# A change to a kernel

A Trainium2 kernel in raw Bass. Each change is traced through the code before it is run; then its result is given, and at the end why.

## The inputs

From the reference program:

~~~python
kernel_name = 'mk_gnn_resnorm_d4_gnn_r8_2c6a7d'
~~~

The reference program's inputs, by name, type and shape:

~~~text
x: float32 [12500, 32]
src: int32 [400000]
dst: int32 [400000]
edge_attr_2: float32 [400000, 2]
edge_attr_3: float32 [400000, 3]
edge_attr_5: float32 [400000, 5]
edge_weight: float32 [400000]
edge_weight1: float32 [400000, 1]
L0_gnn_W: float32 [6, 8, 8]
L1_gnn_weight: float32 [4, 4, 32, 32]
L2_gnn_g: float32 [32, 96]
L2_gnn_mu: float32 [3, 2]
L2_gnn_sigma: float32 [3, 2]
L2_gnn_root: float32 [32, 32]
L2_gnn_bias: float32 [32]
L3_gnn_w1: float32 [1, 64]
L3_gnn_b1: float32 [64]
L3_gnn_w2: float32 [64, 384]
L3_gnn_b2: float32 [384]
~~~

## The kernel

This version passes the check below. Parts that the changes do not touch are left out, as marked.

~~~python
import concourse.bass as bass
from concourse import mybir
from contextlib import ExitStack
import math
F32 = mybir.dt.float32
I32 = mybir.dt.int32
U32 = mybir.dt.uint32
BF16 = mybir.dt.bfloat16
ALU = mybir.AluOpType
ACT = mybir.ActivationFunctionType
AX = mybir.AxisListType
N, E = 12500, 400000
P = 128
TP = E // P
NP, NJ = 125, 100
T = 25
# ... lines 17 to 45 left out
class Count:
    def __init__(self, h):
        self.h, self.n, self.i, self.per, self.first = h, 0, None, 0, 0
# ... lines 49 to 51 left out
    def now(self):
        return self.n if self.i is None else self.i * self.per + self.n
    def enter(self, i, per):
        self.i, self.per, self.first = i, per, self.n
# ... lines 56 to 58 left out
def gnn_kernel(nc, x, src, dst, ea2, ea3, ea5, ew, ew1, W0, W1, G2, MU, SG, ROOT, BIAS, w1, b1, w2, b2, out):
    ctx = ExitStack()
    with ctx:
# ... lines 62 to 67 left out
        def sem(name):
            if name not in sems:
                sems[name] = ctx.enter_context(nc.semaphore("m_" + name))
            return sems[name]
        scan_d = dram("scan", [E, 32])
        T0_d = dram("t0", [N, 128])
        X1_d = dram("x1", [N, 32])
        inj_d = dram("inj", [E + N, 32])
        T2_d = dram("t2", [N, 96])
        T3_d = dram("t3", [N, 32])
        pay_d = dram("pay", [P * NT1, 33])
# ... lines 79 to 88 left out
        endi = sb("endi", [P, NJ], U32)
        endb = sb("endb", [P, 32], U32)
        cross = sb("cross", [P, 4])
        begi = sb("begi", [P, NJ], U32)
        d0i = sb("d0i", [P, 1], I32)
# ... lines 94 to 102 left out
        fe = sb("fe", [P, 1], U32)
        tails = sb("tails", [P, 32])
        frow = sb("frow", [P, 32])
# ... lines 106 to 135 left out
        def barrier(e, name):
            n = barriers[name] = barriers.get(name, 0) + 1
            e.drain().then_inc(sem("bar"), 1)
            e.wait_ge(sem("bar"), 5 * n)
            e.sem_inc(idle2 if name == "sync" else idle, 1)
# ... lines 141 to 148 left out
        bj = lambda a: a[0:NP, :].unsqueeze(2).to_broadcast([NP, NJ, 32])
# ... lines 150 to 167 left out
        bidx = cv(NJ, U32)
# ... lines 169 to 180 left out
        iob = iop.unsqueeze(1).to_broadcast([P, 5, 125])
# ... lines 182 to 198 left out
        S1 = Spread()
        S1.inj = [cv(32 * T) for _ in range(4)]
        S1.at = [cv(2 * T) for _ in range(4)]
        S1.si = [cv(32 * (T + 1)) for _ in range(2)]
        S1.so = [cv(32 * (T + 1)) for _ in range(2)]
        S1.siv = [a.rearrange("p (f t) -> p f t", f=32) for a in S1.si]
        S1.sov = [a.rearrange("p (f t) -> p f t", f=32) for a in S1.so]
        S1.xb = cv(128 * T)
        S1.xT = [cv(512) for _ in range(2)]
        S1.yw = [cv(512) for _ in range(2)]
        S1.tent = cv(8 * T)
        S1.tu = cv(4 * T)
        S1.pay = [cv(33 * T) for _ in range(4)]
        S1.adr = [cv(T, U32) for _ in range(4)]
        S1.pq, S1.pi, S1.pa = cv(T), cv(T, I32), cv(T)
        S1.wt, S1.wl = cv(128), cv(128)
        assert cv.at <= TOP
        S1.tv = ps[7][:, 0:4 * T]
        S1.cen = ps[7][:, 200:204]
        S1.mr = psall[:, 2048:2048 + 32 * (T + 1)]
        S1.mrv = S1.mr.rearrange("p (f t) -> p f t", f=32)
        QUADS = [(4 * g, 4) for g in range(6)] + [(24, 1)]
# ... lines 221 to 234 left out
        for layer in range(3):
# ... lines 236 to 243 left out
            L.idx = [cv(T, U32) for _ in range(3)]
# ... lines 245 to 250 left out
            L.siv = [a.rearrange("p (f t) -> p f t", f=32) for a in L.si]
            L.sov = [a.rearrange("p (f t) -> p f t", f=32) for a in L.so]
            L.mrv = L.mr.rearrange("p (f t) -> p f t", f=32)
            L.sit = [a[:, :, 1:T + 1].rearrange("p f t -> p t f") for a in L.siv]
# ... lines 255 to 280 left out
        L3.idx = [cv(T, U32) for _ in range(4)]
# ... lines 282 to 298 left out
        GROUPS = [(5 * (g // 2) + 3 * (g % 2), 3 - g % 2) for g in range(10)]
# ... lines 300 to 305 left out
        def b3(a, n):
            return a.unsqueeze(3).to_broadcast([P, a.shape[1], a.shape[2], n])
        def bm2(a, n):
            return a.unsqueeze(2).to_broadcast([P, a.shape[1], n, a.shape[2]])
# ... lines 310 to 334 left out
        def vector_setup(e):
# ... lines 336 to 349 left out
            e.tensor_copy(fe[:, :], fef[:, :]).then_inc(dv.up(), 1)
# ... lines 351 to 361 left out
            e.tensor_tensor(ohh, hhi.unsqueeze(2).to_broadcast([P, C5, 125]), io125[:, :].unsqueeze(1).to_broadcast([P, C5, 125]), ALU.is_equal).then_inc(dv.up(), 1)
            e.tensor_tensor(ohl, hlo.unsqueeze(2).to_broadcast([P, C5, NJ]), io125[:, 0:NJ].unsqueeze(1).to_broadcast([P, C5, NJ]), ALU.is_equal).then_inc(dv.up(), 1)
# ... lines 364 to 384 left out
        def vector_ends(e):
            e.tensor_copy(nid[0:NP], nidi[0:NP, :]).then_inc(dv.up(), 1)
            e.memset(bcf, float(2 * E)).then_inc(dv.up(), 1)
            e.memset(icf, float(2 * E)).then_inc(dv.up(), 1)
# ... lines 389 to 411 left out
            e.tensor_scalar(bcf[0:NP], cnt[0:NP, :], 0.0, float(2 * E), ALU.is_equal, ALU.mult).then_inc(dv.up(), 1)
# ... lines 413 to 419 left out
            e.scalar_tensor_tensor(out=icf[0:NP], in0=icf[0:NP], scalar=float(E), in1=junk[0:NP, 0:NJ], op0=ALU.add, op1=ALU.mult).then_inc(dv.up(), 1)
# ... lines 421 to 458 left out
        def onehot(e, n, sl):
            return e.tensor_tensor(O[sl], h5[:, :, bass.ds(n, 1)].to_broadcast([P, 5, 125]), iob, ALU.is_equal)
        def vector_starts(e):
# ... lines 462 to 489 left out
            for b in range(0, 125, 25):
                after(e)
                e.tensor_tensor(
                    big.rearrange("p (t b) -> p t b", t=27), cum[0:NP, b:b + 25].unsqueeze(1).to_broadcast([NP, 27, 25]),
                    tid[0:NP].unsqueeze(2).to_broadcast([NP, 27, 25]), ALU.is_le).then_inc(dv.up(), 1)
# ... lines 495 to 504 left out
            e.tensor_scalar(lst[0:NP, 1:2], ps[6][0:NP, 1:2], 0.0, float(5 * E), ALU.is_equal, ALU.mult).then_inc(dv.up(), 1)
# ... lines 506 to 518 left out
            e.memset(var[:, 0:32], float(5 * E)).then_inc(dv.up(), 1)
# ... lines 520 to 530 left out
        def vector_chunk1(e, c, i, k):
            s4, s2 = k % 4, k % 2
# ... lines 533 to 543 left out
            pq, pi, pa, ai = S1.pq, S1.pi, S1.pa, S1.adr[s4].bitcast(I32)
            pay = S1.pay[s4].rearrange("p (t c) -> p t c", c=33)
            def outer(t0, t1, name):
                up(e.tensor_tensor(xb[:, t0:t1], so_[:, t0:t1].unsqueeze(2).to_broadcast([P, t1 - t0, 4, 32]),
                                   tv[:, t0:t1].unsqueeze(3).to_broadcast([P, t1 - t0, 4, 32]), ALU.mult), name)
# ... lines 549 to 551 left out
            def rank(q):
# ... lines 553 to 556 left out
                up(e.tensor_reduce(pq[:, 5 * q:5 * q + 5].unsqueeze(2), tm, AX.X, ALU.add))
            def mix(g):
                t0, n = QUADS[g]
# ... lines 560 to 563 left out
                up(e.tensor_tensor(w.rearrange("p (t o a) -> p t o a", t=n, a=4), y,
                                   tu[:, t0:t0 + n].unsqueeze(2).to_broadcast([P, n, 32, 4]), ALU.mult), f"mx{g}")
                prev()
                up(e.tensor_reduce(pay[:, t0:t0 + n, 0:32], w.rearrange("p (t o a) -> p t o a", t=n, a=4), AX.X, ALU.add))
            e.wait_ge(sem(f"at1_{s4}"), nth4(0 if i is None else i, k) * 16)
            e.wait_ge(sem("p1_b"), c * 2 + 2)
            up(e.tensor_tensor(S1.tent.rearrange("p (q m) -> p q m", m=4), S1.at[s4].unsqueeze(2).to_broadcast([P, 2 * T, 4]),
                               S1.cen.unsqueeze(1).to_broadcast([P, 2 * T, 4]), ALU.subtract), "tent")
            up(e.tensor_copy(S1.siv[s2][:, :, 0:1], S1.sov[1 - s2][:, :, T:T + 1]))
# ... lines 573 to 585 left out
            e.wait_ge(sem(f"sc{s4}"), (0 if i is None else i * 400) + (416 if k == 4 else 16))
# ... lines 587 to 608 left out
            up(e.tensor_copy(S1.adr[s4], pa), "adr")
# ... lines 610 to 629 left out
        def vector_rows2(e, c, i, k, b):
# ... lines 631 to 633 left out
            e.tensor_tensor(F1.OHv[b], numbers2(k, b).to_broadcast([P, 4, 5, NJ]),
                            iop[:, 0:NJ].unsqueeze(1).unsqueeze(1).to_broadcast([P, 4, 5, NJ]), ALU.is_equal).then_inc(dv.up(), 1)
# ... lines 636 to 647 left out
        def vector_chunk2(e, c, i, k):
            i_ = 0 if i is None else i
            vector_rows2(e, c, i_, k, 0)
            if i is None:
# ... lines 652 to 673 left out
        def vector_root(e, b):
# ... lines 675 to 677 left out
            e.tensor_tensor(to, fr, biasg[0:NP, :].unsqueeze(1).to_broadcast([NP, nj, 32]), ALU.add).then_inc(dv.up(), 1)
# ... lines 679 to 775 left out
        def vector_layer2(e, L, i, k):
# ... lines 777 to 783 left out
            e.tensor_tensor(DV, bm2(a2, 3), mug[:, :].rearrange("p (k d) -> p k d", k=3).unsqueeze(1).to_broadcast([P, T, 3, 2]), ALU.subtract).then_inc(dv.up(), 1)
# ... lines 785 to 787 left out
            e.tensor_tensor(DF, DF, sgg[:, :].unsqueeze(1).to_broadcast([P, T, 6]), ALU.mult).then_inc(dv.up(), 1)
# ... lines 789 to 800 left out
        ORDER = ("mA0 mB0 mA1 mB1 bk0 mA2 mB2 r1 bk1 mA3 mB3 bk2 mA4 mB4 r3 mA5 mB5 r4 al0 mA6 mB6 r5 sc al1 "
# ... lines 802 to 804 left out
        BACK3 = ("bk0", "bk1", "bk2", "sc")
        def v3(c, name):
            return c * PER3 + (mk["base3"] + AT3[name])
        def along3(e, k, j):
            f_ = L3.gb[k % 4][:, :, 8:32].rearrange("p t (j v) -> p t j v", j=3)
            return e.tensor_tensor(L3.gp[j].rearrange("p (t c v) -> p t c v", t=T, c=3), f_[:, :, j].unsqueeze(2).to_broadcast([P, T, 3, 8]),
                                   frp[k % 2][:, :, :, j:j + 1].to_broadcast([P, T, 3, 8]), ALU.mult)
        def back3(e, k, q):
            Sv = L3.sums[k % 2][:, :, 8:32].rearrange("p t (c u) -> p t c u", c=3)
            return e.tensor_tensor(L3.bp[q].rearrange("p (t u o) -> p t u o", t=T, u=8), Sv[:, :, q].unsqueeze(3).to_broadcast([P, T, 8, 3]),
                                   frp[k % 2][:, :, q].unsqueeze(2).to_broadcast([P, T, 8, 3]), ALU.mult)
        def vector_chunk3(e, c, i, k, first=False, last=False):
# ... lines 817 to 825 left out
            def mul(g):
                t0, n = GROUPS[g]
# ... lines 828 to 832 left out
                if g in ONPE:
                    m = 3 * ONPE.index(g)
                    e.tensor_tensor(
                        L3.prodA[:, m:m + 3], Rg[:, :, 0:256].rearrange("p t (v b) -> p t v b", v=16),
                        L3.G[s2][:, t0:t0 + n].unsqueeze(3).to_broadcast([P, n, 16, 16]), ALU.mult).then_inc(dv.up(), 1)
                    e.tensor_tensor(
                        L3.prodE[:, 2 * m:2 * m + 6], Rg[:, :, 256:384].unsqueeze(2).to_broadcast([P, n, 2, 128]),
                        L3.GE[s2][:, t0:t0 + n].rearrange("p t a v -> p (t a) v").unsqueeze(3).to_broadcast([P, 2 * n, 16, 8]), ALU.mult).then_inc(dv.up(), 1)
# ... lines 841 to 844 left out
                e.tensor_tensor(
                    pr[:, :, 0:256].rearrange("p t (b v) -> p t b v", v=16), Rg[:, :, 0:256].rearrange("p t (b v) -> p t b v", v=16),
                    L3.G[s2][:, t0:t0 + n].unsqueeze(2).to_broadcast([P, n, 16, 16]), ALU.mult).then_inc(dv.up(), 1)
                e.tensor_tensor(
                    pr[:, :, 256:512], Rg[:, :, 256:384].unsqueeze(2).to_broadcast([P, n, 2, 128]),
                    L3.GE[s2][:, t0:t0 + n].rearrange("p t a v -> p (t a) v").unsqueeze(2).to_broadcast([P, 2 * n, 8, 16]), ALU.mult).then_inc(dv.up(), 1)
            def red(g):
                t0, n = GROUPS[g]
# ... lines 853 to 855 left out
                e.tensor_reduce(L3.sums[s2][:, t0:t0 + n].rearrange("p t c -> p (t c)"),
# ... lines 857 to 886 left out
            back("sc")
# ... lines 888 to 896 left out
        def vector_back3(e, c, k, name):
# ... lines 898 to 904 left out
            else:
                e.wait_ge(dv.h, v3(c - 1, "sc"))
# ... lines 907 to 917 left out
        def vector_edges3(e):
# ... lines 919 to 940 left out
            dv.n = v3(125, "sc")
        vector_body = {0: vector_layer0, 2: vector_layer2}
        DV_CHUNK = {0: 27, 2: 25}
        def vector_edges(e, layer):
# ... lines 945 to 950 left out
            with e.Fori(0, IT) as i:
                dv.enter(i, per)
                for k in range(BODY):
# ... lines 954 to 957 left out
                    e.tensor_copy(L.siv[s2][:, :, 0:1], prev[:, :, T:T + 1]).then_inc(dv.up(), 1)
# ... lines 959 to 965 left out
        def vector_ends_of(e, layer):
            barrier(e, "vector")
            if layer != 1:
                so_ = L3.so[0] if layer == 3 else layers[layer].sov[(BODY - 1) % 2]
                e.tensor_copy(tails[:, :].unsqueeze(2), so_[:, :, T:T + 1]).then_inc(dv.up(), 1)
# ... lines 971 to 973 left out
                e.wait_ge(sem(f"frow{layer}"), 16)
                e.tensor_tensor(frow[:, :], frow[:, :], ps[7][:, 0:32], ALU.add).then_inc(dv.up(), 1)
                mk[layer, "frow"] = dv.n
# ... lines 977 to 980 left out
            else:
                e.memset(agg[0:NP, :], 0.0).then_inc(dv.up(), 1)
                mk[layer, "frow"] = dv.n
# ... lines 984 to 1000 left out
        def vector_norm(e, layer, b):
# ... lines 1002 to 1005 left out
            each = lambda a: a.unsqueeze(2).to_broadcast([NP, nj, 32])
# ... lines 1007 to 1017 left out
            after(e)
            e.tensor_scalar(M, M, 1.0 / 32, None, ALU.mult).then_inc(dv.up(), 1)
            after(e)
            e.tensor_tensor(X3, X3, each(M), ALU.subtract).then_inc(dv.up(), 1)
            after(e)
            e.tensor_tensor(Q, X, X, ALU.mult).then_inc(dv.up(), 1)
            after(e)
            e.tensor_reduce(V, Q3, AX.X, ALU.add).then_inc(dv.up(), 1)
            after(e)
            e.tensor_scalar(V, V, 1.0 / 32, LN_EPS, ALU.mult, ALU.add).then_inc(dv.up(), 1)
            mk[layer, "var", b] = dv.n
            e.wait_ge(sem("sd"), 4 * layer + b + 1)
            e.reciprocal(D, D).then_inc(dv.up(), 1)
            after(e)
            e.tensor_tensor(X3, X3, each(D), ALU.mult).then_inc(dv.up(), 1)
            mk[layer, "xs", b] = dv.n
        def vector_program(e):
            vector_setup(e)
            barrier(e, "vector")
            vector_table0(e)
            vector_ends(e)
            barrier(e, "vector")
            vector_split_src(e)
# ... lines 1041 to 1047 stand in the diff
            vector_ends_of(e, 1)
            barrier(e, "vector")
            vector_edges(e, 2)
            vector_ends_of(e, 2)
            vector_edges3(e)
            vector_ends_of(e, 3)
            barrier(e, "vector")
        def scalar_setup(e):
            e.dma_start(ew_d[0:E].rearrange("(c p t) -> p c t", c=TP // T, p=P), ew.rearrange("(p c t) -> p c t", p=P, t=T)).then_inc(sem("ld_ew"), 16)
            e.dma_start(ew_d[E:E + P * T].rearrange("(o c) -> o c", o=1), ew[0:P * T].rearrange("(o c) -> o c", o=1)).then_inc(sem("ld_ew"), 16)
            for dst_ap, src_ap in (
                (mug[:, :], MU.rearrange("k d -> (k d)").rearrange("(o c) -> o c", o=1).to_broadcast([P, 6])),
                (sgg[:, :], SG.rearrange("k d -> (k d)").rearrange("(o c) -> o c", o=1).to_broadcast([P, 6])),
                (biasg[:, :], BIAS.rearrange("(o c) -> o c", o=1).to_broadcast([P, 32])),
                (w1c[:, 0:1], w1.rearrange("o c -> c o")),
                (w1c[:, 1:2], b1.rearrange("(c o) -> c o", o=1)),
                (w2a[0:64, :], w2),
                (w2a[64:65, :], b2.rearrange("(o c) -> o c", o=1)),
            ):
                e.dma_start(dst_ap, src_ap).then_inc(sem("ld_small"), 16)
            e.wait_ge(sem("ld_ew"), 32)
            e.wait_ge(sem("ld_small"), 16 * 7)
        def scalar_table(e, layer):
            _, st, xT = tb[layer]
            w = 128 if layer == 0 else 96
            def turned(g):
                s = g % 2
                e.wait_ge(sem(f"t{layer}_tr"), g + 1)
                if g > 1:
                    e.wait_ge(sem(f"t{layer}_mm"), 4 * (g - 1))
                e.activation(xT[s], ps[6 + s][:, 0:NP], ACT.Copy).then_inc(sem(f"t{layer}_xT"), 1)
            turned(0)
            for g in range(25):
                if layer == 2 and g in (6, 12):
                    scalar_root(e, 1, g // 6 + 1)
                if g < 24:
                    turned(g + 1)
                for q in range(4):
                    n = 4 * g + q
                    e.wait_ge(sem(f"t{layer}_mm"), n + 1)
                    if q == 0 and g > 3:
                        e.wait_ge(sem(f"t{layer}_st{g % 4}"), 16 * (g // 4))
                    e.activation(st[g % 4][0:NP, w * q:w * q + w], ps[n % 6][0:NP, 0:w], ACT.Copy).then_inc(sem(f"t{layer}_out"), 1)
        def scalar_chunk1(e, c, i, k):
            i_ = 0 if i is None else i
            s4, s2 = k % 4, k % 2
            e.wait_ge(sem(f"sc{s4}"), (0 if i is None else i * 400) + (416 if k == 4 else 16))
# ... lines 1095 to 1101 stand in the diff
            e.activation(S1.tent, S1.tent, ACT.Abs).then_inc(sem("p1_a"), 1)
            e.wait_ge(sem("p1_a"), c + 1)
            for d, o_ in ((1, S1.tv), (0, S1.tu)):
                e.activation(o_.rearrange("p (t m) -> p t m", t=T), te[:, :, d], ACT.Relu, scale=-1.0 / H3C, bias=ones[:, 0:1]).then_inc(sem("p1_b"), 1)
            for g, (t0, n) in enumerate(QUADS):
                xb = (k + g) % 2
                e.wait_ge(sem("p1_t"), c * 7 + (g + 8))
                e.wait_ge(sem("p1_y"), c * 7 + (g + 1))
                e.activation(S1.xT[xb][:, 0:128 * n], ps[6][:, 0:128 * n], ACT.Copy).then_inc(sem("p1_x"), 1)
        def scalar_spread(e):
# ... lines 1112 to 1120 stand in the diff
                    scalar_chunk1(e, i * 4 + k, i, k)
        def scalar_chunk2(e, c, i, k):
            s2 = k % 2
            e.wait_ge(dv.h, v2_sum(c - 2, 4))
            e.activation(F1.ms[s2], xr[:, bass.ds(c * T, T)], ACT.Copy).then_inc(sem("q_m"), 1)
            e.wait_ge(sem(f"ro1_{s2}"), nth2(0 if i is None else i, k) * 16)
            for b in (1, 3):
                e.wait_ge(sem("q_y"), c * 5 + (b + 6))
                for g in range(4):
                    for j in range(5):
                        m = e.activation(F1.OHv[b][:, g, j], io125[:, 0:NJ], ACT.Abs, scale=-1.0, bias=F1.rowv[s2][:, g, 5 * b + j, 32:33])
                m.then_inc(sem("q_d"), 1)
                e.wait_ge(sem("q_d"), c * 2 + (b + 1) // 2)
                e.activation(F1.OH[b], F1.OH[b], ACT.Relu, scale=-1.0, bias=ones[:, 0:1]).then_inc(sem("q_a"), 1)
            if i is not None:
                scalar_store2(e, c - 1, k - 1)
        def scalar_store2(e, c, k):
            e.wait_ge(dv.h, v2_sum(c, 4))
            e.sem_inc(idle2, 1)
            e.dma_start(fold_d.rearrange("(p t) n -> p (t n)", p=P)[:, bass.ds(c * (T * NJ), T * NJ)] if not isinstance(c, int) else
                        fold_d.rearrange("(p t) n -> p (t n)", p=P)[:, c * (T * NJ):(c + 1) * (T * NJ)], F1.row[k % 2]).then_inc(sem(f"rowd1_{k % 2}"), 16)
        def scalar_fold(e):
            for a in range(2):
# ... lines 1144 to 1163 left out
        def scalar_frames3(e, i, k):
            s2 = k % 2
            e.wait_ge(sem(f"fr3_{s2}"), nth2(i, k) * 16)
            e.activation(ps[7][:, 225 * s2:225 * s2 + 225], L3.fr[s2], ACT.Copy).then_inc(sem("ac_M"), 1)
        def scalar_split3(e, c, k):
# ... lines 1169 to 1171 left out
            e.activation(G[:, :, 0:8], L3.gb[k % 4][:, :, 0:8], ACT.Copy)
            e.activation(G[:, :, 8:16], gv[:, :, 0], ACT.Copy)
            e.activation(GE[:, :, 0, 0:8], gv[:, :, 2], ACT.Copy, scale=-1.0)
            e.activation(GE[:, :, 1, 0:8], gv[:, :, 1], ACT.Copy)
            e.activation(GE[:, :, :, 8:16], gv[:, :, 1:3], ACT.Copy).then_inc(sem("ac_G"), 1)
        def scalar_part3(e, c, k):
            e.wait_ge(dv.h, v3(c - 1, "r9"))
            e.wait_ge(sem("ac_V"), c + 1)
            e.activation(L3.si[(k - 1) % 2][:, :, 0:1], L3.so[k % 2][:, :, T:T + 1], ACT.Copy)
            e.activation(L3.sit[(k - 1) % 2][:, :, 0:8], L3.sums[(k - 1) % 2][:, :, 0:8], ACT.Copy)
        def scalar_vectors3(e, c, k):
            e.wait_ge(sem("pe_b"), c + 2)
            e.activation(L3.sit[(k - 1) % 2][:, :, 8:32], L3.rot.rearrange("p (t f) -> p t f", t=T), ACT.Copy).then_inc(sem("ac_B"), 1)
        def scalar_sums3(e, c, k):
            e.wait_ge(sem("pe_v"), c + 2)
            to = L3.sums[k % 2][:, 0:10].rearrange("p (a t) c -> p a t c", a=2)
            e.activation(to[:, :, 0:3, 0:16], L3.vs[:, 0:96].rearrange("p (a t c) -> p a t c", a=2, t=3), ACT.Copy)
            e.activation(to[:, :, 0:3, 16:32], L3.vs[:, 96:192].rearrange("p (a t c) -> p a t c", a=2, t=3), ACT.Copy).then_inc(sem("ac_V"), 1)
        def scalar_row3(e, c, i, k):
            p2 = (k - 1) % 2
            e.wait_ge(dv.h, v3(c, "sc"))
            e.wait_ge(sem(f"rowd3_{p2}"), nth2(i, k - 1) * 16)
            e.activation(L3.row[p2].rearrange("p (t f) -> p t f", t=T), L3.so[p2][:, :, 1:T + 1].rearrange("p f t -> p t f"), ACT.Copy).then_inc(sem("rowc3"), 1)
            e.wait_ge(sem("rowc3"), c + 2)
            at = (c - 1) * (T * 32)
            e.dma_start(scan_d.rearrange("(p t) f -> p (t f)", p=P)[:, at:at + T * 32] if isinstance(c, int) else
                        scan_d.rearrange("(p t) f -> p (t f)", p=P)[:, bass.ds(at, T * 32)], L3.row[p2]).then_inc(sem(f"rowd3_{p2}"), 16)
        def scalar_chunk3(e, c, i, k, first=False, last=False):
            if not first:
                scalar_part3(e, c, k)
            e.activation(L3.mr[k % 2][:, :, 1:T + 1], mask[:, bass.ds(c * T, T)].unsqueeze(1).to_broadcast([P, 32, T]), ACT.Copy)
# ... lines 1203 to 1214 left out
        def scalar_ready3(e):
# ... lines 1216 to 1220 left out
            e.wait_ge(dv.h, mk[2, "frow"])
# ... lines 1222 to 1236 left out
        def scalar_edges(e, layer):
# ... lines 1238 to 1243 left out
            with e.Fori(0, IT) as i:
                for k in range(BODY):
                    s2 = k % 2
                    e.wait_ge(dv.h, i * per + mk[layer, "scan", k - 1] if k else (i - 1) * per + mk[layer, "scan", BODY - 1])
                    e.activation(L.mrv[:, :, 1:T + 1], mask[:, bass.ds(tt(i, k), T)].unsqueeze(1).to_broadcast([P, 32, T]), ACT.Copy).then_inc(sem(f"am{layer}"), 1)
# ... lines 1249 to 1252 left out
                    e.activation(L.row[s2].rearrange("p (t f) -> p t f", t=T), L.sov[s2][:, :, 1:T + 1].rearrange("p f t -> p t f"), ACT.Copy).then_inc(sem(f"rowc{layer}"), 1)
                    e.wait_ge(sem(f"rowc{layer}"), i * 5 + k + 3)
                    e.dma_start(
                        scan_d.rearrange("(p t) f -> p (t f)", p=P)[:, bass.ds(tt(i, k) * 32, T * 32)], L.row[s2]).then_inc(sem(f"rowd{layer}_{s2}"), 16)
            for s2 in range(2):
                e.wait_ge(sem(f"rowd{layer}_{s2}"), (IT * (3 - s2) + 1) * 16)
        def scalar_root(e, layer, b):
            j0, nj = PARTS[b]
            e.wait_ge(dv.h, mk[layer, "var", b])
            e.activation(sd[0:NP, j0:j0 + nj], var[0:NP, j0:j0 + nj], ACT.Sqrt).then_inc(sem("sd"), 1)
        def scalar_ends_of(e, layer):
            barrier(e, "scalar")
            if layer == 2:
                scalar_ready3(e)
            for b, (j0, nj) in enumerate(PARTS):
                if layer != 1 or b < 2:
                    scalar_root(e, layer, b)
                if layer == 2:
                    e.wait_ge(dv.h, mk[2, "xs", b])
                    fr, to = (a[0:NP, 32 * j0:32 * (j0 + nj)].rearrange("p (n f) -> p n f", f=32) for a in (xs, xr))
                    e.activation(to[:, :, 0:8], fr[:, :, 0:8], ACT.Copy)
                    e.activation(to[:, :, 8:32].rearrange("p n (j v) -> p n j v", j=3), fr[:, :, 8:32].rearrange("p n (v j) -> p n j v", j=3), ACT.Copy).then_inc(sem("t3_in"), 1)
        def scalar_program(e):
            scalar_setup(e)
            barrier(e, "scalar")
            scalar_table(e, 0)
            barrier(e, "scalar")
# ... lines 1280 to 1286 stand in the diff
            scalar_ends_of(e, 1)
            scalar_table(e, 2)
            barrier(e, "scalar")
            scalar_edges(e, 2)
            scalar_ends_of(e, 2)
            scalar_edges3(e)
            scalar_ends_of(e, 3)
            barrier(e, "scalar")
        def tensor_setup(e):
            e.wait_ge(dv.h, mk["dg"])
            e.matmul(ps[0][:, 0:P], ones[:, :], dg, start=True, stop=True).then_inc(sem("pe_setup"), 1)
            e.wait_ge(dv.h, mk["heads"])
            for c in range(C5):
                m = e.matmul(ps[1][0:NP, 0:NJ], ohh[:, c], ohl[:, c], start=c == 0, stop=c == C5 - 1)
            m.then_inc(sem("pe_setup"), 1)
            e.wait_ge(dv.h, mk["hcum"])
            e.matmul(ps[2][0:NP, 0:1], tri[0:NP, 0:NP], hcum[0:NP, NJ - 1:NJ], start=True, stop=True).then_inc(sem("pe_setup"), 1)
        def tensor_table(e, layer):
            wt, _, xT = tb[layer]
            e.wait_ge(sem(f"ld_wt{layer}"), 16 * 3)
            for g in range(25):
                s = g % 2
                for h in ((0, 1) if g == 0 else (g + 1,)):
# ... lines 1310 to 1333 left out
        def tensor_chunk1(e, c, k):
            def turn(g):
                t0, n = QUADS[g]
                e.wait_ge(dv.h, v1(c, "oA" if t0 < 12 else "oB"))
                e.wait_ge(sem("p1_x"), c * 7 + (g + 1))
                for t in range(n):
                    m = e.transpose(ps[6][:, 128 * t:128 * t + 128], S1.xb[:, 128 * (t0 + t):128 * (t0 + t) + 128], ident[:, :])
                m.then_inc(sem("p1_t"), 1)
            def weigh(g):
                t0, n = QUADS[g]
# ... lines 1344 to 1406 left out
        def tensor_chunk3(e, c, k, first=False, last=False):
            hv_ = L3.HS[k % 2].rearrange("h (p t) -> h p t", p=P)
            def radial(g):
                t0, n = GROUPS[g]
# ... lines 1411 to 1413 left out
                for t in range(n):
                    m = e.matmul(ps[BANK[g] + t][:, 0:384], hv_[:, :, t0 + t], L3.w2v if g in ONPE else w2r[:, :], start=True, stop=True)
# ... lines 1416 to 1475 left out
                tensor_turn3(e, L3.bp, q, "pe_b")
        def tensor_edges(e, layer):
            L = layers[layer]
            if layer == 0:
                both(e, ones[0:1, :], zr[0:1].rearrange("p (a b) -> p a b", a=5)[:, :, 0:125], True).then_inc(sem("cnt_pe"), 5)
            barrier(e, "tensor")
            if layer == 0:
                with e.Fori(0, IT) as i:
                    for k in range(BODY):
                        tensor_layer0(e, L, i, k)
        def tensor_ends_of(e, layer):
            barrier(e, "tensor")
            if layer != 1:
                e.wait_ge(dv.h, mk[layer, "tails"])
                e.matmul(ps[7][:, 0:32], mfix[:, :], tails[:, :], start=True, stop=True).then_inc(sem(f"pe_tail{layer}"), 1)
            if layer == 0:
                tensor_starts(e)
        def tensor_program(e):
            tensor_setup(e)
            barrier(e, "tensor")
            tensor_table(e, 0)
            barrier(e, "tensor")
# ... lines 1498 to 1504 stand in the diff
            tensor_ends_of(e, 1)
            tensor_table(e, 2)
            barrier(e, "tensor")
            tensor_edges(e, 2)
            tensor_ends_of(e, 2)
            tensor_edges3(e)
            tensor_ends_of(e, 3)
            barrier(e, "tensor")
        def gpsimd_setup(e):
            e.iota(nidi[:, :], [[1, NJ]], base=0, channel_multiplier=NJ).then_inc(sem("po_setup"), 1)
            e.iota(io_i, [[1, 125]], base=0, channel_multiplier=0).then_inc(sem("po_setup"), 1)
            e.iota(pidi[:, :], [[0, 1]], base=TP - 1, channel_multiplier=TP).then_inc(sem("po_setup"), 1)
            e.memset(ones[:, :], 1.0).then_inc(sem("po_setup"), 1)
            e.memset(ident[:, :], 0.0).then_inc(sem("po_setup"), 1)
            e.wait_ge(sem("po_setup"), 5)
            e.affine_select(out=ident[:, :], in_=ident[:, :], compare_op=ALU.not_equal, fill=1.0,
                            base=0, pattern=[[-1, P]], channel_multiplier=1).then_inc(sem("po_setup"), 1)
            e.affine_select(out=tri[:, :], in_=ones[:, :], compare_op=ALU.is_gt, fill=0.0,
                            base=0, pattern=[[1, P]], channel_multiplier=-1).then_inc(sem("po_setup"), 2)
        def gpsimd_ends(e):
            e.wait_ge(dv.h, mk["bidx"])
            for j in range(NJ):
                if j > 5:
                    e.wait_ge(dv.h, mk["blk", j - 6])
                e.indirect_dma_start(
                    blk[j % 6], None, dblk, bass.IndirectOffsetOnAxis(ap=bidx[:, j:j + 1], axis=0)).then_inc(sem(f"bg{j % 6}"), 16)
        def gpsimd_chunk1(e, c, i, k):
            s4 = k % 4
            e.wait_ge(dv.h, v1(c, "adr"))
            held(e)
            e.wait_ge(sem("p1_lo"), c + 1)
            held(e)
            for t in range(T):
# ... lines 1538 to 1546 stand in the diff
                for k in range(1, 5):
                    gpsimd_chunk1(e, i * 4 + k, i, k)
            for s in range(4):
                e.wait_ge(sem(f"sc{s}"), (32 if s == 0 else 31) * 400 + 16)
            held(e)
        def gpsimd_chunk3(e, c, i, k):
            s = k % 4
            e.wait_ge(sem(f"ix3_{s}"), nth4(i, k) * 16)
            held(e)
            e.wait_ge(dv.h, v3(c - 4, "mA0"))
            held(e)
            for t in range(T):
                e.indirect_dma_start(
                    L3.gb[s][:, t], None, T3_d, bass.IndirectOffsetOnAxis(ap=L3.idx[s][:, t:t + 1], axis=0)).then_inc(sem(f"g3_{s}"), 16)
        def gpsimd_edges3(e):
            e.wait_ge(sem("st_t3"), 64)
            held(e)
            gpsimd_chunk3(e, 0, 0, 0)
            with e.Fori(0, 31) as i:
                for k in range(1, 5):
                    gpsimd_chunk3(e, i * 4 + k, i, k)
        def gpsimd_edges(e, layer):
            L = layers[layer]
            barrier(e, "gpsimd")
            with e.Fori(0, IT) as i:
                for k in range(BODY):
# ... lines 1573 to 1578 left out
                    for t in range(T):
                        e.indirect_dma_start(
                            L.gb[s][:, t * L.CW:(t + 1) * L.CW], None, L.tab,
                            bass.IndirectOffsetOnAxis(ap=L.idx[s][:, t:t + 1], axis=0)).then_inc(sem(f"g{layer}_{s}"), 16)
        def gpsimd_ends_of(e, layer):
            barrier(e, "gpsimd")
            if layer == 0:
                e.iota(tid_i, [[1, 27]], base=0, channel_multiplier=27).then_inc(sem("po_tid"), 1)
            if layer != 1:
                e.indirect_dma_start(frow[:, :], None, scan_d, bass.IndirectOffsetOnAxis(ap=fe[:, 0:1], axis=0)).then_inc(sem(f"frow{layer}"), 16)
                e.wait_ge(dv.h, mk[layer, "frow"])
                e.indirect_dma_start(scan_d, bass.IndirectOffsetOnAxis(ap=fe[:, 0:1], axis=0), frow[:, :], None).then_inc(sem(f"frow{layer}"), 16)
                e.wait_ge(sem(f"frow{layer}"), 32)
            else:
                e.wait_ge(dv.h, mk[layer, "frow"])
            if layer == 1:
                for f in range(32):
                    e.indirect_dma_start(
                        agg[:, NJ * f:NJ * f + NJ], None, fold_d,
                        bass.IndirectOffsetOnAxis(ap=endb[:, f:f + 1], axis=0), bounds_check=P * Q1 - 1, oob_is_err=False).then_inc(sem("ng1"), 16)
                return
            for b, (j0, nj) in enumerate(PARTS):
                for j in range(j0, j0 + nj):
                    e.indirect_dma_start(
                        agg[:, 32 * j:32 * j + 32], None, scan_d,
                        bass.IndirectOffsetOnAxis(ap=endi[:, j:j + 1], axis=0), bounds_check=E - 1, oob_is_err=False).then_inc(sem(f"ng_{b}"), 16)
# ... lines 1605 to 1616 stand in the diff
            gpsimd_ends(e)
            barrier(e, "gpsimd")
# ... lines 1619 to 1625 stand in the diff
            gpsimd_ends_of(e, 1)
            barrier(e, "gpsimd")
            gpsimd_edges(e, 2)
            gpsimd_ends_of(e, 2)
            gpsimd_edges3(e)
            gpsimd_ends_of(e, 3)
            barrier(e, "gpsimd")
        def sync_setup(e):
            e.dma_start(dsti, dst_v).then_inc(sem("ld_dst"), 16)
            e.wait_ge(dv.h, 1)
            e.dma_start(xs[0:NP, :], x_v).then_inc(sem("ld_x"), 16)
            e.dma_start(d0i[:, :], dst_v[:, 0:1]).then_inc(sem("ld_d0i"), 16)
            e.dma_start(heads, dst.rearrange("(p c b) -> p c b", p=P, b=BL)[:, :, 0]).then_inc(sem("ld_heads"), 16)
            e.wait_ge(sem("ld_x"), 16)
            e.wait_ge(sem("ld_d0i"), 16)
        def sync_table(e, layer):
            wt, st, _ = tb[layer]
            if layer == 0:
                e.wait_ge(dv.h, mk["wt0"])
                for k in (0, 2):
                    e.dma_start(wt[0:8, (0 if k == 0 else 8):(8 if k == 0 else 16)], W0[k]).then_inc(sem("ld_w0"), 16)
                for j in range(3):
                    for k, o in ((1, 16), (3, 40), (5, 64)):
# ... lines 1649 to 1655 left out
                e.wait_ge(sem("ld_w2"), 32)
            for q in range(1, 4):
                e.dma_start(wt[32 * q:32 * q + 32], wt[0:32]).then_inc(sem(f"ld_wt{layer}"), 16)
            tab, w = (T0_d, 512) if layer == 0 else (T2_d, 384)
            for g in range(25):
                s = g % 4
                e.wait_ge(sem(f"t{layer}_out"), 4 * g + 4)
                e.dma_start(tab.rearrange("(p j) c -> p (j c)", p=NP)[:, w * g:w * g + w], st[s][0:NP]).then_inc(sem(f"t{layer}_st{s}"), 16)
            for s in range(4):
                e.wait_ge(sem(f"t{layer}_st{s}"), 16 * (7 if s == 0 else 6))
        def sync_ends(e):
            e.wait_ge(dv.h, mk["cle"])
            e.dma_start(cle_d[1:N + 1].rearrange("(p j) -> p j", p=NP), cle[0:NP]).then_inc(sem("st_cle"), 16)
            e.dma_start(cle_d[0:1].rearrange("(p j) -> p j", p=1), cst[0:1, 0:1]).then_inc(sem("st_cle"), 16)
            e.wait_ge(sem("st_cle"), 32)
            e.dma_start(prevc[0:NP], cle_d[0:N].rearrange("(p j) -> p j", p=NP)).then_inc(sem("ld_prevc"), 16)
        def sync_chunk1(e, c, k):
            s4 = k % 4
            e.wait_ge(sem("p1_si"), c + 1)
            e.sem_inc(idle2, 1)
            e.dma_start(S1.inj[s4], inj_d[0:E, :].rearrange("(p t) f -> p (t f)", p=P)[:, bass.ds(c * (32 * T), 32 * T)]).then_inc(sem(f"inj1_{s4}"), 16)
            e.wait_ge(dv.h, v1(c - 4, "tent"))
            e.sem_inc(idle2, 1)
# ... lines 1679 to 1691 stand in the diff
            e.sem_inc(idle2, 1)
            e.dma_start(F1.rows[s2].rearrange("p (g w) -> p g w", g=4),
                        pay_d.rearrange("(p g q) c -> p g (q c)", p=P, g=4)[:, :, bass.ds(c * (33 * T), 33 * T)]).then_inc(sem(f"ro1_{s2}"), 16)
        def sync_fold(e):
            barrier(e, "sync")
            sync_chunk2(e, 0, 0)
            with e.Fori(0, NC1 // 4) as i:
                for k in range(1, 5):
                    sync_chunk2(e, i * 4 + k, k)
        def sync_rows3(e, c, i, k):
            s = k % 4
            e.wait_ge(dv.h, v3(c - 4, "mA0"))
            e.sem_inc(idle2, 1)
            e.dma_start(L3.idx[s].bitcast(I32), src_v[:, bass.ds(c * T, T)]).then_inc(sem(f"ix3_{s}"), 16)
        def sync_attr3(e, c, k):
            s = k % 2
            e.dma_start(L3.fr[s], Y_d[:, bass.ds(c * (T * 9), T * 9)]).then_inc(sem(f"fr3_{s}"), 16)
            e.dma_start(L3.ds[s][0:64], ew_d.rearrange("(o c) -> o c", o=1)[:, bass.ds(c * (P * T), P * T)].to_broadcast([64, P * T])).then_inc(sem(f"ds3_{s}"), 16)
        def sync_edges3(e):
            with e.Fori(0, 31) as i:
                for k in range(1, 5):
                    c = i * 4 + k
# ... lines 1714 to 1721 left out
        def sync_edges(e, layer):
# ... lines 1723 to 1727 left out
            with e.Fori(0, IT) as i:
                for k in range(BODY):
# ... lines 1730 to 1734 left out
                    e.dma_start(L.idx[s].bitcast(I32), src_v[:, bass.ds(tt(i, k), T)]).then_inc(sem(f"ix{layer}_{s}"), 16)
                    if layer == 0:
                        for o, w_, a_ in ((0, 1, ew1), (1, 3, ea3), (4, 5, ea5)):
                            e.dma_start(L.at[s][:, o * T:(o + w_) * T], a_.rearrange("(p t) d -> p (t d)", p=P)[:, bass.ds(tt(i, k) * w_, T * w_)]).then_inc(sem(f"at0_{s}"), 16)
                        e.dma_start(pay_d.rearrange("(p t) c -> p (t c)", p=P)[:, bass.ds(i * 4356 + k * 858, 924 if k == 4 else 858)], agg[:, 0:924 if k == 4 else 858]).then_inc(sem("fill_p"), 16)
                        e.dma_start(inj_d[0:E, :].rearrange("(p t) f -> p (t f)", p=P)[:, bass.ds(tt(i, k) * 32, 800)], agg[:, 924:1724]).then_inc(sem("fill_z"), 16)
                    elif layer == 2:
                        e.dma_start(L.at[s], ea2.rearrange("(p t) d -> p (t d)", p=P)[:, bass.ds(tt(i, k) * 2, T * 2)]).then_inc(sem(f"at2_{s}"), 16)
                        e.wait_ge(dv.h, (i - ago) * per + mk[2, "Rn", b_])
                        e.sem_inc(idle2, 1)
                        e.dma_start(L.dirs[s], ea3.rearrange("(p t) d -> p (t d)", p=P)[:, bass.ds(tt(i, k) * 3, T * 3)]).then_inc(sem(f"dr2_{s}"), 16)
                    if layer == 2:
                        e.wait_ge(dv.h, i * per + mk[2, "Y", k])
                        e.sem_inc(idle2, 1)
                        e.dma_start(Y_d[:, bass.ds(tt(i, k) * 9, T * 9)], L.YS[s]).then_inc(sem(f"yst{s}"), 16)
            if layer == 0:
                e.wait_ge(sem("fill_p"), 125 * 16)
                e.wait_ge(sem("fill_z"), 125 * 16)
            if layer == 2:
                e.dma_start(Y_d[:, TP * 9:(TP + T) * 9], L.YS[1]).then_inc(sem("yst1"), 16)
                for k, last in ((0, 3), (1, 4), (2, 2)):
                    e.wait_ge(sem(f"yst{k}"), nth3(IT - 1, last) * 16 + (32 if k == 1 else 16))
        def sync_ends_of(e, layer):
            barrier(e, "sync")
            if layer == 0:
                e.wait_ge(dv.h, mk["til"])
                e.dma_start(til_d.rearrange("(p j) -> p j", p=NP), tilb[0:NP]).then_inc(sem("st_til"), 16)
                e.wait_ge(sem("st_til"), 16)
                for g in range(4):
                    e.dma_start(kc[32 * g:32 * g + 32], til_d[g * Q1:g * Q1 + Q1].rearrange("(o t) -> o t", o=1).to_broadcast([32, Q1])).then_inc(sem("ld_kc"), 16)
                e.wait_ge(sem("ld_kc"), 16 * 4)
# ... lines 1766 to 1775 stand in the diff
                                fold_d.rearrange("(g f t) n -> g f t n", g=4, f=32)[r:r + 1, :, Q1 - 1].to_broadcast([NP, 32, NJ])).then_inc(sem("ld_tail"), 16)
                e.wait_ge(sem("ld_tail"), 16 * 3)
            if layer == 2:
                sync_rows3(e, 0, 0, 0)
                sync_attr3(e, 0, 0)
                sync_attr3(e, 1, 1)
                for b, (j0, nj) in enumerate(PARTS):
                    e.wait_ge(sem("t3_in"), b + 1)
                    e.dma_start(T3_d.rearrange("(p j) c -> p (j c)", p=NP)[:, 32 * j0:32 * (j0 + nj)], xr[0:NP, 32 * j0:32 * (j0 + nj)]).then_inc(sem("st_t3"), 16)
            if layer == 3:
                for b, (j0, nj) in enumerate(PARTS):
                    e.wait_ge(dv.h, mk[3, "xs", b])
                    e.dma_start(out.rearrange("(p j) f -> p (j f)", p=NP)[:, 32 * j0:32 * (j0 + nj)], xs[0:NP, 32 * j0:32 * (j0 + nj)]).then_inc(sem("out"), 16)
                e.wait_ge(sem("out"), 64)
        def sync_program(e):
            sync_setup(e)
            barrier(e, "sync")
            sync_table(e, 0)
            sync_ends(e)
            barrier(e, "sync")
            e.dma_start(swi, src_v).then_inc(sem("ld_src"), 16)
# ... lines 1797 to 1803 stand in the diff
            sync_ends_of(e, 1)
            sync_table(e, 2)
            barrier(e, "sync")
            sync_edges(e, 2)
            sync_ends_of(e, 2)
            sync_edges3(e)
            sync_ends_of(e, 3)
            barrier(e, "sync")
        blk_ = ctx.enter_context(nc.Block())
        blk_.vector(vector_program)
        blk_.scalar(scalar_program)
        blk_.tensor(tensor_program)
        blk_.gpsimd(gpsimd_program)
        blk_.sync(sync_program)
_INS = ["x", "src", "dst", "edge_attr_2", "edge_attr_3", "edge_attr_5", "edge_weight", "edge_weight1", "L0_gnn_W",
        "L1_gnn_weight", "L2_gnn_g", "L2_gnn_mu", "L2_gnn_sigma", "L2_gnn_root", "L2_gnn_bias", "L3_gnn_w1",
        "L3_gnn_b1", "L3_gnn_w2", "L3_gnn_b2"]
def kernel(**inputs):
    import numpy as _np
    import concourse.bacc as _bacc
    from concourse.bass_utils import run_bass_kernel_spmd as _run
    nc = _bacc.Bacc("TRN2", target_bir_lowering=False, num_devices=1)
    arrays, args = {}, []
# ... lines 1827 to 1834 left out
~~~

## The check

Each version is built for the chip and then run in the instruction-level simulator with its race detector on. The run must end, and the outputs must be finite and agree with the reference within bounds. A version can fail by a data race, a semaphore race, a deadlock, NaN or inf, wrong values, a read of memory that it has not written, or a refusal by the build. The simulator fills memory that was never written with NaN and refuses most reads of bytes that still belong to an earlier tile.

## Change 1, to the kernel above

~~~diff
--- before.py
+++ after.py
@@ -1041,7 +1041,6 @@
             barrier(e, "vector")
             vector_edges(e, 0)
             vector_ends_of(e, 0)
-            barrier(e, "vector")
             vector_spread(e)
             barrier(e, "vector")
             vector_fold(e)
@@ -1095,7 +1094,11 @@
             e.activation(S1.pay[s4].rearrange("p (t c) -> p t c", c=33)[:, :, 32:33], lo[:, bass.ds(c * T, T)].unsqueeze(2), ACT.Copy).then_inc(sem("p1_lo"), 1)
             e.wait_ge(sem(f"inj1_{s4}"), nth4(i_, k) * 16)
             e.wait_ge(dv.h, v1(c - 1, "scan"))
-            e.activation(S1.siv[s2][:, :, 1:T + 1].rearrange("p f t -> p t f"), S1.inj[s4].rearrange("p (t f) -> p t f", t=T), ACT.Copy)
+            if i is None:
+                e.wait_ge(sem("ld_d0"), 16)
+                e.activation(S1.siv[0][:, :, 1:2], frow[:, :].unsqueeze(2), ACT.Copy)
+            t0 = 1 if i is None else 0
+            e.activation(S1.siv[s2][:, :, 1 + t0:T + 1].rearrange("p f t -> p t f"), S1.inj[s4][:, 32 * t0:].rearrange("p (t f) -> p t f", f=32), ACT.Copy)
             e.activation(S1.mrv[:, :, 1:T + 1], mask[:, bass.ds(c * T, T)].unsqueeze(1).to_broadcast([P, 32, T]), ACT.Copy).then_inc(sem("p1_si"), 1)
             te = S1.tent.rearrange("p (t d m) -> p t d m", t=T, d=2)
             e.wait_ge(dv.h, v1(c, "tent"))
@@ -1112,9 +1115,9 @@
             e.sem_inc(sem("p1_b"), 2)
             e.sem_inc(sem("p1_si"), 4)
             e.sem_inc(sem("p1_x"), 1)
-            barrier(e, "scalar")
             e.wait_ge(sem("ld_wt1"), 64)
             e.activation(S1.wt.rearrange("p (o a) -> p o a", a=4), S1.wl.rearrange("p (a o) -> p o a", a=4), ACT.Copy).then_inc(sem("p1_w"), 1)
+            barrier(e, "scalar")
             scalar_chunk1(e, 0, None, 0)
             with e.Fori(0, 31) as i:
                 for k in range(1, 5):
@@ -1280,7 +1283,6 @@
             barrier(e, "scalar")
             scalar_edges(e, 0)
             scalar_ends_of(e, 0)
-            barrier(e, "scalar")
             scalar_spread(e)
             barrier(e, "scalar")
             scalar_fold(e)
@@ -1498,7 +1500,6 @@
             barrier(e, "tensor")
             tensor_edges(e, 0)
             tensor_ends_of(e, 0)
-            barrier(e, "tensor")
             tensor_spread(e)
             barrier(e, "tensor")
             tensor_fold(e)
@@ -1538,9 +1539,6 @@
                 e.indirect_dma_start(
                     pay_d, bass.IndirectOffsetOnAxis(ap=S1.adr[s4][:, t:t + 1], axis=0), S1.pay[s4][:, 33 * t:33 * t + 33], None).then_inc(sem(f"sc{s4}"), 16)
         def gpsimd_spread(e):
-            for s in range(4):
-                e.indirect_dma_start(
-                    S1.pay[s][:, 0:32], None, scan_d, bass.IndirectOffsetOnAxis(ap=fe[:, 0:1], axis=0)).then_inc(sem(f"sc{s}"), 16)
             barrier(e, "gpsimd")
             gpsimd_chunk1(e, 0, None, 0)
             with e.Fori(0, 31) as i:
@@ -1605,12 +1603,16 @@
             if layer == 0:
                 for b, (j0, nj) in enumerate(PARTS):
                     e.wait_ge(dv.h, mk[0, "xs", b])
+                    if b == 2:
+                        e.wait_ge(sem("st_x1"), 64)
+                        e.indirect_dma_start(frow[:, :], None, X1_d, bass.IndirectOffsetOnAxis(ap=d0i[:, :].bitcast(U32), axis=0)).then_inc(sem("ld_d0"), 16)
+                        for s in range(4):
+                            e.indirect_dma_start(
+                                S1.pay[s][:, 0:32], None, scan_d, bass.IndirectOffsetOnAxis(ap=fe[:, 0:1], axis=0)).then_inc(sem(f"sc{s}"), 16)
                     for j in range(j0, j0 + nj):
                         e.indirect_dma_start(
                             inj_d, bass.IndirectOffsetOnAxis(ap=begi[:, j:j + 1], axis=0), xs[:, 32 * j:32 * j + 32], None,
                             bounds_check=E + N - 1, oob_is_err=False).then_inc(sem("injs"), 16)
-                e.wait_ge(sem("st_x1"), 64)
-                e.indirect_dma_start(frow[:, :], None, X1_d, bass.IndirectOffsetOnAxis(ap=d0i[:, :].bitcast(U32), axis=0)).then_inc(sem("ld_d0"), 16)
         def gpsimd_program(e):
             gpsimd_setup(e)
             barrier(e, "gpsimd")
@@ -1619,7 +1621,6 @@
             barrier(e, "gpsimd")
             gpsimd_edges(e, 0)
             gpsimd_ends_of(e, 0)
-            barrier(e, "gpsimd")
             gpsimd_spread(e)
             barrier(e, "gpsimd")
             barrier(e, "gpsimd")
@@ -1679,13 +1680,10 @@
             e.dma_start(S1.at[s4], ea2.rearrange("(p t) d -> p (t d)", p=P)[:, bass.ds(c * (2 * T), 2 * T)]).then_inc(sem(f"at1_{s4}"), 16)
         def sync_spread(e):
             barrier(e, "sync")
-            for b in range(4):
-                e.dma_start(S1.wl[32 * b:32 * b + 32].rearrange("p (a o) -> p a o", o=32), W1[:, b].rearrange("a i o -> i a o")).then_inc(sem("ld_wt1"), 16)
             sync_chunk1(e, 0, 0)
             with e.Fori(0, 31) as i:
                 for k in range(1, 5):
                     sync_chunk1(e, i * 4 + k, k)
-            e.wait_ge(sem("ld_wt1"), 64)
         def sync_chunk2(e, c, k):
             s2 = k % 2
             e.wait_ge(sem("q_y"), c * 5 + 5)
@@ -1766,10 +1764,9 @@
                 for b, (j0, nj) in enumerate(PARTS):
                     e.wait_ge(dv.h, mk[0, "xs", b])
                     e.dma_start(X1_d.rearrange("(p j) c -> p (j c)", p=NP)[:, 32 * j0:32 * (j0 + nj)], xs[0:NP, 32 * j0:32 * (j0 + nj)]).then_inc(sem("st_x1"), 16)
+                for q in range(4):
+                    e.dma_start(S1.wl[32 * q:32 * q + 32].rearrange("p (a o) -> p a o", o=32), W1[:, q].rearrange("a i o -> i a o")).then_inc(sem("ld_wt1"), 16)
                 e.wait_ge(sem("injs"), 16 * NJ)
-                e.wait_ge(sem("ld_d0"), 16)
-                e.dma_start(inj_d[0:E, :].rearrange("(p t) f -> p t f", p=P)[:, 0], frow[:, :]).then_inc(sem("st_d0"), 16)
-                e.wait_ge(sem("st_d0"), 16)
             if layer == 1:
                 for r in range(3):
                     e.dma_start(F1.tail[r][0:NP].rearrange("p (f n) -> p f n", f=32),
@@ -1797,7 +1794,6 @@
             barrier(e, "sync")
             sync_edges(e, 0)
             sync_ends_of(e, 0)
-            barrier(e, "sync")
             sync_spread(e)
             barrier(e, "sync")
             sync_fold(e)
~~~

### Trace

1. The hunks, in order.
- Vector, scalar, tensor, gpsimd and sync programs: one `barrier` between `*_ends_of(e, 0)` and `*_spread(e)` goes, once on each of the five engines.
- `scalar_chunk1`: when `i is None`, column 1 of `S1.siv[0]` comes from `frow` after a wait on `ld_d0`; the copy from `S1.inj` then covers t = 1..24. Other trips keep t = 0..24.
- `scalar_spread`: the wait on `ld_wt1` and the copy `S1.wl` to `S1.wt` move before the barrier.
- `gpsimd_spread`: four gathers from `scan_d` into `S1.pay[s][:, 0:32]` leave. They reappear in `gpsimd_ends_of` at b == 2, behind `st_x1` >= 64, beside the `X1_d` to `frow` gather.
- `sync_spread`: the four `W1` loads into `S1.wl` move to `sync_ends_of`; the trailing `ld_wt1` wait goes.
- `sync_ends_of`: the wait on `ld_d0`, the store of `frow` to row 0 of each partition in `inj_d`, and `st_d0` go.

2. Do the barrier counts still agree? Each call does `n = barriers[name] + 1`, increments `bar` once and waits for `5 * n`. One call is removed per engine, so if n was 6 on one engine it was 6 on all, and all later calls shift together. An engine cannot reach its next increment before all five have made the current one. The counts agree.

3. Can the gpsimd wait at b == 2 hang? It needs `st_x1` = 64, four stores. Sync issues one per part after `e.wait_ge(dv.h, mk[0, "xs", b])`, b = 0..3, with no wait on gpsimd's injection between them. Before that sync waits for `st_til` and `ld_kc`, its own DMAs. Vector needs the `ng_b` gathers for `xs` of part 3; gpsimd issues all of those in the earlier loop over `PARTS`. Scalar's square roots wait only on `var`. Thus 64 arrives while gpsimd stands at b == 2, and the scatters of parts 2 and 3 follow. Sync's `injs` >= 16 * 100 is met afterwards: the same 100 scatters. No cycle.

4. Can scalar hang before the barrier? `e.wait_ge(sem("ld_wt1"), 64)` needs the four `W1` loads, which sync issues before waiting on `injs` and before any barrier of the spread. They depend on `xs` parts only, and scalar has finished its `scalar_root` calls for layer 0 by then. The printed increments of `ld_wt1` are these four: 4 * 16 = 64. The table loads use `ld_wt0` and `ld_wt2`. No hang and no second source.

5. Is `frow` right and ordered? Earlier uses in layer 0: gather under `frow0`, vector add counted by `mk[layer, "frow"]`, scatter back, then `e.wait_ge(sem(f"frow{layer}"), 32)` on gpsimd itself. The new overwrite comes later on gpsimd's program, after the scatter's completion, so both reader and writer are done. Its source `X1_d` is whole because `st_x1` is at 64 for four DMAs. The Trainium skill's DMA page says only the full count means data has landed; 64 of exactly four 16s is that full count.
The new reader, scalar, waits `ld_d0` >= 16, a single DMA. The next printed write to `frow` is the layer 2 gather, many barriers later, each with a drain. Layer 1 skips that gather by `layer != 1`. Closed.

6. Are the values the same? Before, `inj_d[0:E]` as "(p t) f", row t = 0 of each partition p, held `frow[p]`, and only chunk 0 reads row 0. Now chunk 0 (k = 0, s2 = 0, s4 = 0) puts `frow` at siv column 1, which was t = 0. The rest: out columns 2..25, 24 of them, viewed [128, 24, 32]; in `S1.inj[0][:, 32:]`, 768 elements as 24 by 32. Trip c = 1 has t0 = 0: columns 1..25 from 800 elements. Last trip c = 124 (i = 30, k = 4): the same. The frow operand is [128, 32, 1] on both sides. All are SBUF to SBUF fp32 copies on ScalarE, which is legal.
Row 0 in `inj_d` still gets loaded but not used; `fill_z` wrote zeros there, and that fill was awaited at the end of `sync_edges`. Nothing unwritten is read.

7. Does the new first activation race on `siv[0]`? It comes after `e.wait_ge(dv.h, v1(c - 1, "scan"))`. Vector's carry copy writes column 0 only; the other activation writes columns 2..25. The copies precede the one carrying `p1_si` on ScalarE's strict FIFO, and vector's scan learns of them as it did of the one earlier copy. Sync's reload of `S1.inj[0]` also follows `p1_si`. Closed.

8. Does the removal of the `inj_d` store leave a wait dangling? `st_d0` was incremented and awaited only there. `ld_d0` moves to scalar. Sync's first `inj_d` load now stands behind `injs` = 1600, all scatters, so no DRAM write is left open against it.

9. Do early writes to `S1` memory hit layer 0 data? `S1` is carved with `cv`, and what shares those bytes is in left-out lines. The ordering can still be examined. The pay gathers run after `st_x1` = 64, hence after vector's `mk[0, "xs", 3]`, the last instruction of `vector_norm`. The `W1` loads follow sync's own wait for that count. The `S1.wt` copy follows `ld_wt1`. So all three come after vector's normalisation of every part and scalar's roots. `vector_starts` writes `var[:, 0:32]`, which the norm reuses, and sync awaits `til` ahead of `xs`, so it reads as earlier than the norm. `tilb` is read by a DMA awaited with `st_til`. The remaining readers in flight are the scatters from `xs` with `begi` and the X1 stores; `begi` is its own `sb` tensor. That `xs` lies outside the carve is not printed, but the old gathers into pay did not meet it either, because the barrier stood before them; this stays a residual risk. `frow` is an `sb` tensor.

10. The pay gathers read `scan_d` at `fe`: the fold-back scatter has landed (`frow0` = 32), and no printed `scan_d` write comes before layer 2. They give each `sc{s}` its 16 once; chunk 0 and chunks 1..3 wait 16, chunk 4 waits 416 = 16 + 25 * 16. The counts are unchanged, and the scatters into `pay_d` come after the barrier.

11. What do vector and tensor do in their spread before its barrier? Those lines are left out. With the extra barrier gone, tensor may run from `tensor_starts` into its spread while vector is still in the norm. Whether it touches PSUM there is not shown. Scalar's `sem_inc` calls on `p1_b`, `p1_si` and `p1_x` still precede the remaining barrier, and their printed waiters come after it.

12. Weighing: no printed line gives a fault. The riskiest new access is the early gather into `S1.pay`, with the `S1.wl` loads; `e.wait_ge(sem("st_x1"), 64)` and sync's wait on `mk[0, "xs", b]` for every b close it against the norm. The residue is in unseen aliasing and unseen spread prologues. The forecast is a pass.

Verdict before the run: it passes the check (chance of passing: 77 in 100).

### Result

The version passed the check. It also gave the right result on a Trainium2 chip.

## Why change 1 passed

A near version failed with a data race:

~~~text
RaceCondition: Single-core race (core 0)
WRITE(d_inj) without proper synchronization with prior op WRITE(d_inj) that updates m_injs to 816, but this WRITE only waited on m_injs >= 768. Both are SDMA packets (numbered per (queue, engine) ring, over the whole run, in the order their producers registered them): prior is packet #3382 on SWDGE queue 0 (qPoolDynamic) engine 8; current is packets on HWDGE queue of SP (qSPDynamicHW) engines 0,1,2,3,4,5,6,7,8,9,10,11,12,13,14,15 (#815 on engine 0): different DMA queues, and nothing but a waited semaphore orders packets across queues. Remedy: wait the earlier DMA's semaphore before issuing the [cut]
[cut]
~~~

From that version to this one:

~~~diff
--- before.py
+++ after.py
@@ -1095,5 +1095,9 @@
             e.wait_ge(sem(f"inj1_{s4}"), nth4(i_, k) * 16)
             e.wait_ge(dv.h, v1(c - 1, "scan"))
-            e.activation(S1.siv[s2][:, :, 1:T + 1].rearrange("p f t -> p t f"), S1.inj[s4].rearrange("p (t f) -> p t f", t=T), ACT.Copy)
+            if i is None:
+                e.wait_ge(sem("ld_d0"), 16)
+                e.activation(S1.siv[0][:, :, 1:2], frow[:, :].unsqueeze(2), ACT.Copy)
+            t0 = 1 if i is None else 0
+            e.activation(S1.siv[s2][:, :, 1 + t0:T + 1].rearrange("p f t -> p t f"), S1.inj[s4][:, 32 * t0:].rearrange("p (t f) -> p t f", f=32), ACT.Copy)
             e.activation(S1.mrv[:, :, 1:T + 1], mask[:, bass.ds(c * T, T)].unsqueeze(1).to_broadcast([P, 32, T]), ACT.Copy).then_inc(sem("p1_si"), 1)
             te = S1.tent.rearrange("p (t d m) -> p t d m", t=T, d=2)
@@ -1606,6 +1610,4 @@
                             e.indirect_dma_start(
                                 S1.pay[s][:, 0:32], None, scan_d, bass.IndirectOffsetOnAxis(ap=fe[:, 0:1], axis=0)).then_inc(sem(f"sc{s}"), 16)
-                    if b == 3:
-                        e.wait_ge(sem("st_d0"), 16)
                     for j in range(j0, j0 + nj):
                         e.indirect_dma_start(
@@ -1765,7 +1767,4 @@
                 for q in range(4):
                     e.dma_start(S1.wl[32 * q:32 * q + 32].rearrange("p (a o) -> p a o", o=32), W1[:, q].rearrange("a i o -> i a o")).then_inc(sem("ld_wt1"), 16)
-                e.wait_ge(sem("ld_d0"), 16)
-                e.dma_start(inj_d[0:E, :].rearrange("(p t) f -> p t f", p=P)[:, 0], frow[:, :]).then_inc(sem("st_d0"), 16)
-                e.wait_ge(sem("st_d0"), 16)
                 e.wait_ge(sem("injs"), 16 * NJ)
             if layer == 1:
~~~

The place most likely to break was row 0 of each partition in `inj_d`. `fill_z` writes it, a scatter through `begi` may write it, and the original kernel then stored `frow` there. That store was safe against the scatters in the original because sync had passed `e.wait_ge(sem("injs"), 16 * NJ)`, 1600, meaning all 100 scatters had landed.

The near version put the `st_d0` store ahead of that wait, behind `ld_d0` only. Its message names the pair: an SP write of `inj_d` against the Pool scatter that raises `injs` to 816 (51 × 16), with only 768 (48 × 16) known to be waited. Its wait on `st_d0` at b == 3 held back only the last part's scatters.

This version has no such store. `frow` goes straight to column 1 of `S1.siv[0]` after `ld_d0` reaches 16, and the `S1.inj` copy fills columns 2 to 25, so row 0 in DRAM no longer matters. Sync's first `inj_d` load stands behind 1600.

The deciding rule is in the message and in the Trainium skill's DMA page: DMAs on different queues are ordered only by a waited completion semaphore. Why the checker credits 768 is not printed.

The trace in hindsight. Steps 6 and 8 decided it: the copies from `frow` and `S1.inj` together give the same 25 columns, and the load stands behind 1600, which is 100 × 16. Step 12, though, ranked the early `S1.pay` gather as riskiest, while the near version broke on the `inj_d` store. Step 8 treated that store's removal mainly as a matter of dangling waits and did not ask what moving it would have raced with. Steps 9 and 11 rested on left-out lines: the `cv` aliasing, and the spread prologues of vector and tensor. The simulator's pass reports no race there in this run, and the chip's right result agrees, but the layout itself stays unprinted.

To carry over. When a store to DRAM is moved or removed beside indirect scatters into the same tensor from another DMA queue, find the full-count semaphore wait that separates them. If the store goes, check that every reader takes its value from the new place.
